# A change to a kernel

A Trainium2 kernel in raw Bass. Each change is traced through the code before it is run; then its result is given, and at the end why.

## The inputs

From the reference program:

~~~python
kernel_name = 'mk_seq_postln_d1_jaxref_r8_c4c50a'
~~~

The reference program's inputs, by name, type and shape:

~~~text
L0_attn_x: float32 [2, 1024, 256]
L0_attn_w_aq: float32 [4, 4, 256, 128]
L0_attn_w_ak: float32 [4, 256, 128]
L0_attn_w_av: float32 [4, 256, 128]
L0_attn_w_ao: float32 [4, 4, 128, 256]
L0_ffn_gate_w: float32 [256, 64]
L0_ffn_bias: float32 [64]
L0_ffn_w_gate: float32 [64, 256, 96]
L0_ffn_w_up: float32 [64, 256, 96]
L0_ffn_w_down: float32 [64, 96, 256]
L0_ffn_ws_gate: float32 [256, 96]
L0_ffn_ws_up: float32 [256, 96]
L0_ffn_ws_down: float32 [96, 256]
~~~

## The kernel

This version passes the check below. Parts that the changes do not touch are left out, as marked.

~~~python
from contextlib import ExitStack
import numpy as np
import concourse.bass as bass
from concourse import mybir
ALU = mybir.AluOpType
ACT = mybir.ActivationFunctionType
AX_X = mybir.AxisListType.X
F32 = mybir.dt.float32
F32R = mybir.dt.float32r
BF16 = mybir.dt.bfloat16
U32 = mybir.dt.uint32
P = 128
B, T, M = 2, 1024, 256
G, H, D = 4, 4, 128
NT = T // P
TILES = B * NT
MC = M // P
HD = H * D
NEG = -1e30
EPS = 1e-5
E, K, F = 64, 6, 96
EG, KG = 8, 4
SCALE = 2.5
CAP = 2 * (256 * K // E)
PAIRS = E // 2
HOMES = 28
SLOT_CUTS = (0, 2, 8, 16, PAIRS)
SLOT_CHUNKS = len(SLOT_CUTS) - 1
CHUNK_AT = {n: g for g, n in enumerate(SLOT_CUTS[:-1])}
EB = 4
TURNS = 2
TABLES = 2 * TURNS
HALF = P // 2
TOKENS = B * T
TABLE = TOKENS + P
FINAL = 8
PER_ROW = TOKENS // P // FINAL
W_AT, T_AT, ROW = M, M + E, M + E + 4
FAR = 1.0e5
ABOVE, GONE = 1e30, -3e38
SLOTS = E * HALF
UNITS = TILES * G
HEADS = UNITS * H
PTB = 3
LAG = 2
RING = 3
XB = 3
POOL_TILES = range(4, NT)
BLOCKS = ["K", "V", 0, 1, 2, 3]
SPLIT_AT = {("xt", 0): ["K"], ("qkt", 0, "K"): [0], ("qkt", 0, 0): [1, "V"], ("score", 0, 0): [2, 3]}
BLOCKS_IN_TURN = [n for names in SPLIT_AT.values() for n in names]
def blocks(u):
    return u // G % NT + 1
BETWEEN = [
    (("qkt", 1), 0, (1, 0, 0, 0)),
    (("proj", 2), 0, (2, 1, 1, 1)),
    (("qkt", 2), 0, (6, 5, 4, 4)),
    (("proj", 3), 0, (6, 6, 5, 5)),
    (("qkt", 3), 0, (8, 8, 8, 8)),
    (("xt",), 1, (6, 7, 7, 6)),
    (("proj", "K"), 1, (10, 9, 9, 9)),
    (("qkt", "K"), 1, (12, 11, 11, 11)),
    (("proj", 0), 1, (12, 11, 12, 11)),
    (("qkt", 0), 1, (13, 13, 14, 14)),
    (("proj", 1), 1, (13, 13, 14, 14)),
    (("proj", "V"), 1, (14, 12, 14, 14)),
    (("pick", 6), -2, (1, 1, 0, 0)),
    (("pick", 7), -2, (1, 1, 1, 1)),
    (("count",), -2, (2, 1, 2, 2)),
    (("place",), -2, (3, 3, 3, 3)),
    (("outproj",), -1, (6, 7, 6, 6)),
# ... lines 72 to 84 left out
AT_START = [("qkt", "K"), ("proj", 0), ("qkt", 0), ("proj", 1), ("proj", "V")]
def schedule():
    seq, waiting = [], []
    def product():
        u, j = waiting.pop(0)
        seq.append(("pv", u, j))
        if j == blocks(u) - 1:
            seq.append(("omul", u))
    def lagging(n):
        u, h = divmod(n, H)
        for j in range(-(-h * blocks(u) // H), -(-(h + 1) * blocks(u) // H)):
            seq.append(("ptrans", u, j))
            waiting.append((u, j))
            if len(waiting) > LAG:
                product()
            yield j
    def drain(below):
        while waiting and waiting[0][0] < below:
            product()
    def misc(i, at):
        out = []
        for step, ahead, heads in BETWEEN:
            tile = i + ahead
            if heads[min(i % NT, len(heads) - 1)] != at or not 0 <= tile < TILES:
                continue
            if not (ahead == 1 and tile % NT == 0 and step in AT_START):
                out.append((step[0], tile) + step[1:])
        return out
    late = H + 1
    for n in range(HEADS):
        u, h = divmod(n, H)
        i, g = divmod(u, G)
        if n % (NT * G * H) == 0:
            if i == 0:
                seq += [("xt", 0), ("proj", 0, "K")]
            seq += [("qkt", i, "K"), ("proj", i, 0)]
            if i:
                for m in range(n - late, n):
                    for _ in lagging(m):
                        pass
                drain(u)
            seq += [("qkt", i, 0), ("proj", i, 1), ("proj", i, "V")]
        seq.append(("score", u, h))
        before = n - late
        first = True
        if before >= 0 and before // (NT * G * H) == n // (NT * G * H):
            for _ in lagging(before):
                if first:
                    seq.append(("exp", u, h))
                first = False
        if first:
            seq.append(("exp", u, h))
        if (g, h) == (1, 2):
            drain(i * G)
        seq += misc(i, n % (G * H))
    p = TILES - 1
    seq += [("pick", p - 1, 6), ("pick", p - 1, 7), ("count", p - 1), ("place", p - 1)]
    for m in range(HEADS - late, HEADS):
        for _ in lagging(m):
            pass
    drain(UNITS)
    seq += [(s, p) for s in ("outproj", "norm", "x1t", "rtr")] + [("pick", p, n) for n in range(8)]
    seq += [(s, p) for s in ("count", "place", "shared", "ht", "sd")]
    return seq
def by_pool(step):
    return step[1] % NT in POOL_TILES
RINGED = ("xt", "proj", "qkt", "ptrans", "outproj", "x1t", "rtr", "ht", "count", "sd")
def ring_places(seq):
    places, n = {}, 0
    for s in seq:
        if s[0] in RINGED:
            places[s] = (n % RING, n // RING)
            n += 1
    return places
SEQ = schedule()
PLACE = ring_places(SEQ)
PT_AT = {s[1:]: n for n, s in enumerate(s for s in SEQ if s[0] == "ptrans")}
PT_ALL = len(PT_AT)
PROJ_AT = {s[1:]: n for n, s in enumerate(s for s in SEQ if s[0] == "proj")}
ROPE_AT = {k: n for n, k in enumerate(k for k in PROJ_AT if k[1] != "V")}
QKT_AT = {s[1:]: n for n, s in enumerate(s for s in SEQ if s[0] == "qkt")}
assert [s[1:] for s in SEQ if s[0] == "qkt"] == list(ROPE_AT)
def build(nc, x, w_aq, w_ak, w_av, w_ao, gate_w, bias, w_gate, w_up, w_down, ws_gate, ws_up, ws_down,
          rope_cos, rope_sin, out):
    slot_rows = nc.dram_tensor("slot_rows", (E * HALF, ROW), F32, kind="Internal").ap()
    inverses = nc.dram_tensor("inverses", (2, P * H), F32, kind="Internal").ap()
    sums = nc.dram_tensor("sums", (TABLES * TABLE, M), F32, kind="Internal").ap()
    xf = x.rearrange("b t m -> (b t) m")
    of = out.rearrange("b t m -> (b t) m")
    with ExitStack() as ctx:
        def sb(name, shape, dt, where=ctx):
            return where.enter_context(nc.sbuf_tensor(name, shape, dt))
        def sem(name):
            return ctx.enter_context(nc.semaphore(name))
        ident = sb("ident", [P, P], F32)
        ident_bf = sb("ident_bf", [P, P], BF16)
        causal_bf = sb("causal_bf", [P, P], BF16)
        before_bf = sb("before_bf", [P, P], BF16)
        ones_bf = sb("ones_bf", [P, P], BF16)
        minus_half = sb("minus_half", [P, 1], F32)
        slots_left = sb("slots_left", [P, E], F32)
        row_base = sb("row_base", [P, PAIRS], F32)
        spare = sb("spare", [P, 1], F32)
        pool_cell = sb("pool_cell", [P, 1], F32)
        dve_cell = sb("dve_cell", [P, 1], F32)
        act_cell = sb("act_cell", [P, 1], F32)
        bias_sb = sb("bias_sb", [P, E], F32)
        blank = sb("blank", [P, ROW], F32)
        token = sb("token", [P, 1], F32)
        taken = sb("taken", [P, E], BF16)
        wr_hi = sb("wr_hi", [P, MC, 256], F32R)
        wr_lo = sb("wr_lo", [P, MC, 256], F32R)
        wsd_hi = sb("wsd_hi", [F, M], F32R)
        wsd_lo = sb("wsd_lo", [F, M], F32R)
        att = ExitStack()
        w_hi = sb("w_hi", [P, 6, H, MC, D], F32R, att)
        w_lo = sb("w_lo", [P, 6, H, MC, D], F32R, att)
        kt_hi = sb("kt_hi", [P, G, T], F32R, att)
        kt_lo = sb("kt_lo", [P, G, T], F32R, att)
        qt_hi = sb("qt_hi", [P, 2, HD], F32R, att)
        qt_lo = sb("qt_lo", [P, 2, HD], F32R, att)
        probs = sb("probs", [P, 2, H, T], F32, att)
        pt = sb("pt", [P, PTB, HD], F32, att)
        v_sb = sb("v_sb", [P, NT, G * D], F32, att)
        wo = sb("wo", [P, G * H, M], F32, att)
        ot = sb("ot", [P, G, HD], F32, att)
        cos_sb = sb("cos_sb", [P, NT, D // 2], F32, att)
        sin_sb = sb("sin_sb", [P, NT, D // 2], F32, att)
        x_sb = sb("x_sb", [P, XB, M], F32, att)
        xt_hi = sb("xt_hi", [P, MC, P], F32R, att)
        xt_lo = sb("xt_lo", [P, MC, P], F32R, att)
        q_cos = sb("q_cos", [P, H, 2, D // 2], F32, att)
        q_sin = sb("q_sin", [P, H, 2, D // 2], F32, att)
        q_rot = sb("q_rot", [P, H, 2, D // 2], F32, att)
        neg_max = sb("neg_max", [P, 8], F32, att)
        row_sum = sb("row_sum", [P, 2, H], F32, att)
        inv_sum = sb("inv_sum", [P, 2, H], F32, att)
        inv_row = sb("inv_row", [P, 2, HD], F32, att)
        row = sb("row", [P, 2, ROW], F32, att)
        y_sb = sb("y_sb", [P, M], F32, att)
        stats = sb("stats", [P, 6], F32, att)
        mean_var = sb("mean_var", [P, 2], F32, att)
        var_eps = sb("var_eps", [P, 1], F32, att)
        rstd = sb("rstd", [P, 1], F32, att)
        x1t_hi = sb("x1t_hi", [P, MC, P], F32R, att)
        x1t_lo = sb("x1t_lo", [P, MC, P], F32R, att)
        sig = sb("sig", [P, E + F], F32, att)
        hid = sb("hid", [P, F], F32, att)
        ht_hi = sb("ht_hi", [F, P], F32R, att)
        ht_lo = sb("ht_lo", [F, P], F32R, att)
        z_sb = sb("z_sb", [P, M], F32, att)
        biased = sb("biased", [P, E], F32, att)
        top2 = sb("top2", [P, EG, 8], F32, att)
        group = sb("group", [P, EG + KG], F32, att)
        group_top = sb("group_top", [P, 8], F32, att)
        group_left = sb("group_left", [P, EG + KG], F32, att)
        barred = sb("barred", [P, EG], F32, att)
        open_ = sb("open_", [P, E + 8 - K], F32, att)
        top8 = sb("top8", [P, 8], F32, att)
# ... lines 244 to 274 left out
        s_ps = ctx.enter_context(nc.psum_tensor("s_ps", [P, 2, T], F32))
        o_ps = ctx.enter_context(nc.psum_tensor("o_ps", [P, 512], F32))
        ring = ctx.enter_context(nc.psum_tensor("ring", [P, RING, 512], F32))
# ... lines 278 to 308 left out
        pv_done = sem("pv_done")
        inv_ready = sem("inv_ready")
        inv_stored = sem("inv_stored")
        inv_loaded = [sem(f"inv_loaded{n}") for n in range(2)]
        o_ready = sem("o_ready")
        attn_ready = sem("attn_ready")
# ... lines 315 to 352 left out
        def score_cols(n):
            few = blocks(n // H) <= 4
            start = 512 * (n // 2 % 2) if few else 0
            return slice(start, start + blocks(n // H) * P)
        def scores_used(n):
            few = blocks(n // H) <= 4 and (n < 2 or blocks((n - 2) // H) <= 4)
            return n - 3 if few else n - 1
        GATE_UP = 2 * 2 * MC * F
        def gate_up_weights(n, e, c):
            return wexp[:, n % HOMES, 0:GATE_UP].rearrange("p (e a c f) -> p e a c f", e=2, a=2, c=MC)[:, e, :, c, :]
        def down_weights(n, e):
            return wexp[0:F, n % HOMES, GATE_UP + e * M:GATE_UP + (e + 1) * M]
        def bytes_of(*tiles):
            return sum(int(np.prod(z.shape[1:])) * 4 for z in tiles)
# ... lines 367 to 372 left out
        PASSES = ((0, 0), (0, 1), (1, 0))
        def read(eng, step):
            r, turn = PLACE[step]
            eng.wait_ge(ring_read[r], turn + 1)
        def reader(ins, step):
            ins.then_inc(ring_read[PLACE[step][0]], 1)
        def bank(step):
            return ring[:, PLACE[step][0], :]
        def wide(ap, n):
            return ap.rearrange("p (a x) -> p a x", a=1).to_broadcast([P, n, ap.shape[1]])
        def used(eng, semaphore, n):
            if n > 0:
                eng.wait_ge(semaphore, n)
        def x_bank(n):
            return s_ps[:, 0, n % 2 * 512:n % 2 * 512 + MC * P]
        def gate_bank(n):
            return s_ps[:, 1, n % 2 * 512:n % 2 * 512 + 2 * F]
        def hidden_bank(n):
            return (o_ps[0:F, 0:P], ring[0:F, 2, 0:P])[n % 2]
        def down_bank(n):
            return ring[:, n % 2, 0:M]
        def sum_rows(c):
            if c % 2 == 1:
                return fsum[:, c, 0, :]
            return (ring[:, 0, :], ring[:, 1, :], ring[:, 2, :], o_ps[:, :])[c // 2]
# ... lines 398 to 402 left out
        def _(sp):
            def load_x(i):
                sp.dma_start(x_sb[:, i % XB, :], xf[i * P:(i + 1) * P, :]).then_inc(x_loaded[i % XB], 16)
            load_x(0)
            for name in BLOCKS_IN_TURN:
                n = BLOCKS.index(name)
                src = {"K": w_ak, "V": w_av}.get(name)
                src = w_aq[name] if src is None else src
                sp.dma_start(w_raw[:, n, :].rearrange("p (h y) -> p h y", h=H),
# ... lines 412 to 429 left out
            def load_pair(n):
                k = n % HOMES
                for a, w in enumerate((w_gate, w_up)):
                    dst = wexp[:, k, 0:GATE_UP].rearrange("p (e a y) -> p e a y", e=2, a=2)[:, :, a, :]
                    sp.dma_start(dst, w[2 * n:2 * n + 2, :, :].rearrange("e (p c) f -> p e (c f)", c=MC)
                                 ).then_inc(experts_loaded[k], 16)
                sp.dma_start(wexp[0:F, k, GATE_UP:].rearrange("f (e m) -> f e m", e=2),
                             w_down[2 * n:2 * n + 2, :, :].rearrange("e f m -> f e m")
                             ).then_inc(experts_loaded[k], 16)
            def homes_in(*tiles):
                return min(bytes_of(*tiles) // bytes_of_home, HOMES)
            def blank_sums(i):
                sp.dma_start(table_rows[i * P:(i + 1) * P, 1:, :],
                             blank[:, 0:M].rearrange("p (a r) -> p a r", a=1).to_broadcast([P, TABLES - 1, M])
                             ).then_inc(experts_blank, 16)
# ... lines 445 to 448 left out
            for s in SEQ:
                if s[0] == "xt" and 1 <= s[1] < TILES - 1:
                    i = s[1] + 1
                    if i >= XB:
                        sp.wait_ge(var_ready, i - XB + 1)
                    load_x(i)
                if s[0] == "proj" and s[2] == 3:
                    sp.wait_ge(proj_ready, PROJ_AT[s[1:]] + 1)
                    blank_sums(s[1])
                if s == ("proj", TILES - 1, 3):
                    sp.wait_ge(proj_ready, len(PROJ_AT))
                    for n in range(homes_in(w_hi, w_lo)):
                        load_pair(n)
                if s == ("outproj", TILES - 1):
                    for n in range(homes_in(w_hi, w_lo), homes_in(w_hi, w_lo, kt_hi, kt_lo, qt_hi, qt_lo, probs)):
                        if n == homes_in(w_hi, w_lo):
                            sp.wait_ge(scores_ready, HEADS)
                        if n == homes_in(w_hi, w_lo, kt_hi, kt_lo, qt_hi, qt_lo):
                            sp.wait_ge(ptrans_ready, PT_ALL)
                        load_pair(n)
                if s[0] == "ptrans" and s[2] == 0:
                    u = s[1]
                    sp.wait_ge(inv_ready, u + 1)
                    sp.dma_start(inverses[u % 2, :].rearrange("(h p) -> p h", h=H), inv_sum[:, u % 2, :],
                                 allow_slow_non_contiguous=True).then_inc(inv_stored, 16)
                    sp.wait_ge(inv_stored, 16 * (u + 1))
                    used(sp, o_ready, u - 1)
                    sp.dma_start(inv_row[:, u % 2, :],
                                 inverses[u % 2:u % 2 + 1, :].to_broadcast([P, P * H])
                                 ).then_inc(inv_loaded[u % 2], 16)
                if s[0] == "sd":
                    i = s[1]
                    read(sp, s)
                    sp.dma_start(sums[i * P:(i + 1) * P, :], z_sb[:, :]).then_inc(z_stored, 16)
            sp.wait_ge(z_stored, 16 * TILES)
            sp.wait_ge(attention_left, 1)
            for g in range(2):
                sp.wait_ge(srow_loaded[g], 16)
            for n in range(homes_in(w_hi, w_lo, kt_hi, kt_lo, qt_hi, qt_lo, probs), PAIRS):
                used(sp, dn_ready, n - HOMES + 1)
                load_pair(n)
            for n in range(TURNS):
                sp.wait_ge(erow_sent[n], 16 * (PAIRS // TURNS))
            for c in range(FINAL):
                for a in range(TABLES):
                    sp.dma_start(fsum[:, c, a, :], token_rows[a][:, c, :]).then_inc(fsum_loaded[c], 16)
# ... lines 495 to 499 left out
        def _(pool):
            own = [0]
            def link(ins):
                own[0] += 1
                ins.then_inc(pool_own, 1)
                pool.wait_ge(pool_own, own[0])
            link(pool.memset(ident[:, :], 0.0))
            link(pool.affine_select(out=ident[:, :], in_=ident[:, :], compare_op=ALU.not_equal, fill=1.0, base=0,
                                    pattern=[[-1, P]], channel_multiplier=1))
            pool.memset(pool_cell[:, :], 0.0).then_inc(ident_ready, 1)
            link(pool.memset(blank[:, :], 0.0))
            pool.memset(blank[:, T_AT:T_AT + 1], FAR).then_inc(const_ready, 1)
            link(pool.tensor_copy(ident_bf[:, :], ident[:, :]))
            link(pool.memset(causal_bf[:, :], 0.0))
            link(pool.affine_select(out=causal_bf[:, :], in_=causal_bf[:, :], compare_op=ALU.is_ge, fill=NEG, base=0,
                                    pattern=[[-1, P]], channel_multiplier=1))
            link(pool.memset(before_bf[:, :], 0.0))
            link(pool.affine_select(out=before_bf[:, :], in_=before_bf[:, :], compare_op=ALU.is_ge, fill=1.0, base=0,
                                    pattern=[[-1, P]], channel_multiplier=1))
            link(pool.memset(ones_bf[:, :], 1.0))
            link(pool.memset(minus_half[:, :], -0.5))
            link(pool.memset(taken[:, :], 0.0))
            link(pool.memset(row[:, :, :], 0.0))
            link(pool.memset(group[:, :], ABOVE))
            link(pool.memset(open_[:, :], ABOVE))
            link(pool.iota(slots_left[:, :], pattern=[[-HALF, E]], base=SLOTS, channel_multiplier=0,
                           allow_small_or_imprecise_dtypes=True))
            for e in range(2):
                link(pool.iota(row_base[e * HALF:(e + 1) * HALF, :], pattern=[[0, PAIRS // TURNS], [2 * TABLE, TURNS]],
                               base=e * TABLE, channel_multiplier=0, allow_small_or_imprecise_dtypes=True))
            link(pool.iota(spare[:, :], pattern=[[0, 1]], base=TOKENS, channel_multiplier=1,
                           allow_small_or_imprecise_dtypes=True))
            pool.iota(token[:, :], pattern=[[0, 1]], base=-P, channel_multiplier=1,
                      allow_small_or_imprecise_dtypes=True).then_inc(const_ready, 1)
            for s in SEQ:
                if s[0] == "proj" and s[2] != "V":
                    n = ROPE_AT[s[1:]]
                    read(pool, s)
                    if n >= 1:
                        pool.wait_ge(qkt_ready, n)
                    if by_pool(s):
                        i = s[1] % NT
                        raw = q_cos[:, :, :, :].rearrange("p h a d -> p (h a) d")
                        link(pool.tensor_tensor(q_sin[:, :, :, :].rearrange("p h a d -> p (h a) d"), raw,
                                                wide(sin_sb[:, i, :], 2 * H), ALU.mult))
                        link(pool.tensor_tensor(raw, raw, wide(cos_sb[:, i, :], 2 * H), ALU.mult))
                    pool.tensor_tensor(q_rot[:, :, 0, :], q_cos[:, :, 0, :], q_sin[:, :, 1, :], ALU.subtract)
                    pool.tensor_tensor(q_rot[:, :, 1, :], q_cos[:, :, 1, :], q_sin[:, :, 0, :], ALU.add
                                       ).then_inc(rot_ready, 1)
                if s[0] == "outproj":
                    pool.wait_ge(var_ready, s[1] + 1)
                    pool.tensor_tensor(rstd[:, :], var_eps[:, :], minus_half[:, :], ALU.pow).then_inc(rstd_ready, 1)
                if s[0] == "place":
                    i = s[1]
# ... lines 554 to 561 left out
            pool.wait_ge(experts_blank, 16 * (TILES + 1))
            pool.wait_ge(z_stored, 16 * TILES)
            for n in range(PAIRS):
                if n in CHUNK_AT:
                    pool.wait_ge(slots_known, CHUNK_AT[n] + 1)
                pool.wait_ge(erow_ready, n + 1)
                used(pool, erow_sent[n % TURNS], 16 * (n // TURNS))
                pool.indirect_dma_start(
                    sums[:, :], bass.IndirectOffsetOnAxis(ap=goal_u[:, n:n + 1], axis=0),
                    erow[:, n % EB, :], None, bounds_check=TABLES * TABLE - 1, oob_is_err=True, compute_op=ALU.add
                ).then_inc(erow_sent[n % TURNS], 16)
            for c in range(FINAL):
                pool.wait_ge(fvar_ready, c + 1)
                pool.tensor_tensor(frs[:, c, :], fve[:, c, :], minus_half[:, :].to_broadcast([P, PER_ROW]), ALU.pow
                                   ).then_inc(frs_ready, 1)
        @block.scalar
        def _(act):
            def split(hi, raw):
                return act.activation(hi, raw, ACT.Copy)
            for s in SEQ:
                for name in SPLIT_AT.get(s, []):
                    n = BLOCKS.index(name)
                    act.wait_ge(w_loaded[n], 16)
                    split(w_hi_f[:, n, :], w_raw[:, n, :]).then_inc(whi_ready[n], 1)
                if s == ("score", 0, 0):
                    act.wait_ge(wr_loaded, 48)
                    split(wr_hi[:, :, :], raw_r).then_inc(wmisc_hi_ready, 1)
                    act.wait_ge(wsd_loaded, 16)
                    split(wsd_hi[:, :], raw_d).then_inc(wmisc_hi_ready, 1)
                kind = s[0]
                if kind == "xt":
                    act.wait_ge(xt_ready, s[1] + 1)
                    if s[1] >= 1:
                        act.wait_ge(proj_ready, 6 * s[1])
                    split(xt_hi[:, :, :], bank(s)[:, 0:MC * P].rearrange("p (c t) -> p c t", c=MC)
                          ).then_inc(xt_hi_ready, 1)
                if kind == "proj" and s[2] == "V":
                    act.wait_ge(proj_ready, PROJ_AT[s[1:]] + 1)
                    if s[1] == NT:
                        act.wait_ge(pv_done, PT_ALL // B)
                    reader(act.activation(v_sb[:, s[1] % NT, :], bank(s), ACT.Copy), s)
                if kind == "proj" and s[2] != "V" and by_pool(s):
                    n = ROPE_AT[s[1:]]
                    act.wait_ge(proj_ready, PROJ_AT[s[1:]] + 1)
                    if n >= 1:
                        act.wait_ge(rot_ready, n)
                    reader(act.activation(q_cos[:, :, :, :].rearrange("p h a d -> p (h a d)"), bank(s), ACT.Copy), s)
                if kind == "qkt":
                    i, name = s[1:]
                    act.wait_ge(qkt_ready, QKT_AT[s[1:]] + 1)
# ... lines 612 to 622 left out
                if kind == "exp":
# ... lines 624 to 629 left out
                    else:
                        act.wait_ge(ptrans_ready, PT_AT[(u - 2, blocks(u - 2) - 1)] + 1)
                        act.wait_ge(inv_ready, u - 1)
                    act.activation(probs[:, u % 2, h, 0:blocks(u) * P], s_ps[:, n % 2, score_cols(n)], ACT.Exp,
                                   bias=neg_max[:, n % 8:n % 8 + 1],
                                   accum_out=row_sum[:, u % 2, h:h + 1]).then_inc(probs_ready, 1)
                if kind == "ptrans":
                    n = PT_AT[s[1:]]
                    act.wait_ge(ptrans_ready, n + 1)
                    if n >= PTB:
                        act.wait_ge(pv_done, n - PTB + 1)
                    reader(act.activation(pt[:, n % PTB, :], bank(s), ACT.Copy), s)
                if kind == "x1t":
                    act.wait_ge(x1t_ready, s[1] + 1)
                    if s[1] >= 1:
                        act.wait_ge(rtr_ready, s[1])
                    split(x1t_hi[:, :, :], bank(s)[:, 0:MC * P].rearrange("p (c t) -> p c t", c=MC)
                          ).then_inc(x1t_hi_ready, 1)
                if kind == "rtr":
                    act.wait_ge(rtr_ready, s[1] + 1)
                    if s[1] >= 1:
                        act.wait_ge(picked, s[1])
                    act.activation(sig[:, :], bank(s)[:, 0:E + F], ACT.Exp, scale=-1.0).then_inc(exp_ready, 1)
                if kind == "ht":
                    act.wait_ge(ht_ready, s[1] + 1)
                    if s[1] >= 1:
                        act.wait_ge(sd_ready, s[1])
                    split(ht_hi[:, :], bank(s)[0:F, 0:P]).then_inc(ht_hi_ready, 1)
            act.wait_ge(attention_left, 1)
            act.activation(act_cell[:, :], minus_half[:, :], ACT.Sigmoid)
            act.wait_ge(z_stored, 16 * TILES)
            for n in range(2):
                act.wait_ge(scattered[n], 8 * K * TILES)
            for g in range(SLOT_CHUNKS):
                a, b = SLOT_CUTS[g:g + 2]
                act.dma_start(srow[:, a:b, :], slot_rows[a * P:b * P, :].rearrange("(n p) r -> p n r", p=P)
                              ).then_inc(srow_loaded[g], 16)
            def slots_in(n):
                act.wait_ge(st_ready, n + 1)
                used(act, gu_ready, n - 1)
                act.activation(sxt[:, n % 2, :, :], x_bank(n).rearrange("p (c s) -> p c s", c=MC),
                               ACT.Copy).then_inc(sxt_ready, 1)
            def gate_sig(n):
                act.wait_ge(gu_ready, n + 1)
                used(act, hid_e_ready, n - 1)
                act.activation(gsig[:, n % 2, :], gate_bank(n)[:, 0:F], ACT.Sigmoid).then_inc(gsig_ready, 1)
            def rows_out(n):
                act.wait_ge(dn_ready, n + 1)
                if n in CHUNK_AT:
                    act.wait_ge(slots_known, CHUNK_AT[n] + 1)
                used(act, erow_sent[n % TURNS], 16 * ((n - EB) // TURNS + 1))
                act.activation(erow[:, n % EB, :], down_bank(n), ACT.Copy, scale=slot_w[:, n:n + 1]
                               ).then_inc(erow_ready, 1)
# ... lines 683 to 698 left out
        def _(pe):
            def begin(step):
                r, turn = PLACE[step]
                if turn >= 1:
                    pe.wait_ge(ring_read[r], turn)
            pe.wait_ge(ident_ready, 1)
            for s in SEQ:
                kind = s[0]
                if s == ("score", 0, 0):
                    pe.wait_ge(const_ready, 2)
                if kind in RINGED:
                    begin(s)
                if kind == "xt":
                    i = s[1]
                    pe.wait_ge(x_loaded[i % XB], 16 * (i // XB + 1))
# ... lines 714 to 716 left out
                    ins.then_inc(xt_ready, 1)
                if kind == "proj":
                    i, name = s[1:]
                    n = BLOCKS.index(name)
                    read(pe, ("xt", i))
                    pe.wait_ge(wlo_ready[n], 1)
                    for c in range(MC):
# ... lines 724 to 726 left out
                    ins.then_inc(proj_ready, 1)
                if kind == "qkt":
                    pe.wait_ge(rot_ready, QKT_AT[s[1:]] + 1)
                    for h in range(H):
                        ins = pe.transpose(bank(s)[:, h * P:(h + 1) * P],
                                           q_rot[:, h, :, :].rearrange("p a d -> p (a d)"), ident[:, :])
                    ins.then_inc(qkt_ready, 1)
                if kind == "score":
                    u, h = s[1:]
                    (i, g), n = divmod(u, G), u * H + h
                    read(pe, ("qkt", i, g))
                    if h == 0:
                        read(pe, ("qkt", i, "K"))
                    heads_done = scores_used(n)
                    if heads_done > 0:
# ... lines 742 to 745 left out
                    for a in range(0, width, 512):
# ... lines 747 to 751 left out
                        if last:
                            ins = pe.matmul(s_ps[:, n % 2, c + e - P:c + e], ident_bf[:, :], causal_bf[:, :],
                                            start=False, stop=True)
                    ins.then_inc(scores_ready, 1)
                if kind == "ptrans":
# ... lines 757 to 762 left out
                if kind == "pv":
# ... lines 764 to 766 left out
                    if g == 0 and j == blocks(u) - 1:
                        read(pe, ("proj", i, "V"))
                    if j == 0 and u >= 1:
                        pe.wait_ge(o_ready, u)
# ... lines 771 to 800 left out
                if kind == "count":
                    pe.wait_ge(chose_ready, s[1] + 1)
                    pe.matmul(bank(s)[:, 0:E], before_bf[:, :], chose[:, :], start=True, stop=False)
                    pe.matmul(bank(s)[:, 0:E], ones_bf[:, :], taken[:, :], start=False, stop=True
                              ).then_inc(count_ready, 1)
                if kind == "sd":
# ... lines 807 to 812 left out
            def slots_t(n):
                if n in CHUNK_AT:
                    pe.wait_ge(srow_loaded[CHUNK_AT[n]], 16)
                used(pe, sxt_ready, n - 1)
                xc = srow[:, n, 0:M].rearrange("t (p c) -> t c p", c=MC)
                for c in range(MC):
                    ins = pe.transpose(x_bank(n)[:, c * P:(c + 1) * P], xc[:, c, :], ident[:, :])
                ins.then_inc(st_ready, 1)
            def gate_up(n):
                pe.wait_ge(experts_loaded[n % HOMES], 48 * (n // HOMES + 1))
                pe.wait_ge(sxt_ready, n + 1)
                used(pe, hid_e_ready, n - 1)
                for e in range(2):
                    half = slice(e * HALF, (e + 1) * HALF)
                    for c in range(MC):
                        ins = pe.matmul(gate_bank(n)[half, :], sxt[:, n % 2, c, half], gate_up_weights(n, e, c),
                                        start=(c == 0), stop=(c == MC - 1))
                ins.then_inc(gu_ready, 1)
            def hidden_t(n):
                pe.wait_ge(hid_e_ready, n + 1)
                used(pe, hid_t_ready, n - 1)
                pe.transpose(hidden_bank(n), hid_e[:, n % 2, :], ident[:, :]).then_inc(htr_ready, 1)
            def down(n):
                pe.wait_ge(hid_t_ready, n + 1)
                used(pe, erow_ready, n - 1)
                for e in range(2):
                    half = slice(e * HALF, (e + 1) * HALF)
                    ins = pe.matmul(down_bank(n)[half, :], hid_t[:, n % 2, half], down_weights(n, e),
                                    start=True, stop=True)
                ins.then_inc(dn_ready, 1)
            for n in range(PAIRS + 2):
# ... lines 844 to 857 left out
                for a in range(TABLES):
                    ins = pe.matmul(sum_rows(c), ident[:, :], fsum[:, c, a, :], start=(a == 0), stop=(a == TABLES - 1))
                ins.then_inc(fsum_added, 1)
        @block.vector
        def _(dve):
            def low(lo, raw, hi):
                return dve.tensor_tensor(lo, raw, hi.bitcast(F32), ALU.subtract)
            links = [0]
            def later(ins):
                links[0] += 1
                ins.then_inc(dve_own, 1)
            def settled():
                dve.wait_ge(dve_own, links[0])
            def after(ins):
                later(ins)
                settled()
            def each(ap, n):
                return ap.rearrange("p (x a) -> p x a", a=1).to_broadcast([P, ap.shape[1], n])
            dve.wait_ge(const_ready, 2)
            for s in SEQ:
                for name in SPLIT_AT.get(s, []):
                    n = BLOCKS.index(name)
                    dve.wait_ge(whi_ready[n], 1)
                    low(w_lo_f[:, n, :], w_raw[:, n, :], w_hi_f[:, n, :]).then_inc(wlo_ready[n], 1)
                if s == ("score", 0, 0):
                    dve.wait_ge(wmisc_hi_ready, 2)
                    low(wr_lo[:, :, :], raw_r, wr_hi[:, :, :]).then_inc(wmisc_lo_ready, 1)
                    low(wsd_lo[:, :], raw_d, wsd_hi[:, :]).then_inc(wmisc_lo_ready, 1)
                    dve.wait_ge(wmisc_lo_ready, 2)
                kind = s[0]
                if kind == "xt":
                    dve.wait_ge(xt_hi_ready, s[1] + 1)
                    reader(low(xt_lo[:, :, :], bank(s)[:, 0:MC * P].rearrange("p (c t) -> p c t", c=MC),
                               xt_hi[:, :, :]), s)
                if kind == "proj" and s[2] != "V" and not by_pool(s):
                    i, n = s[1], ROPE_AT[s[1:]]
                    dve.wait_ge(proj_ready, PROJ_AT[s[1:]] + 1)
                    if n >= 1:
                        dve.wait_ge(rot_ready, n)
                    if n == 0:
                        dve.wait_ge(table_loaded, 32)
                    src = bank(s).rearrange("p (x d) -> p x d", d=D // 2)
                    dve.tensor_tensor(q_cos[:, :, :, :].rearrange("p h a d -> p (h a) d"), src,
                                      wide(cos_sb[:, i % NT, :], 2 * H), ALU.mult)
                    reader(dve.tensor_tensor(q_sin[:, :, :, :].rearrange("p h a d -> p (h a) d"), src,
                                             wide(sin_sb[:, i % NT, :], 2 * H), ALU.mult), s)
                if kind == "qkt":
                    i, name = s[1:]
                    dve.wait_ge(qk_hi_ready, QKT_AT[s[1:]] + 1)
                    if name == "K":
                        kt_cols = slice(i % NT * P, (i % NT + 1) * P)
                        reader(low(kt_lo[:, :, kt_cols], bank(s).rearrange("p (g t) -> p g t", g=G),
                                   kt_hi[:, :, kt_cols]), s)
                    else:
                        u = i * G + name
                        reader(low(qt_lo[:, u % 2, :], bank(s), qt_hi[:, u % 2, :]), s)
                if kind == "score":
                    u, h = s[1:]
                    n = u * H + h
                    dve.wait_ge(scores_ready, n + 1)
                    dve.tensor_reduce(neg_max[:, n % 8:n % 8 + 1], s_ps[:, n % 2, score_cols(n)], AX_X, ALU.max,
                                      negate=True).then_inc(max_ready, 1)
                if kind == "ptrans" and s[2] == 0:
                    u = s[1]
                    dve.wait_ge(probs_ready, H * (u + 1))
                    used(dve, inv_stored, 16 * (u - 1))
                    dve.reciprocal(inv_sum[:, u % 2, :], row_sum[:, u % 2, :]).then_inc(inv_ready, 1)
                if kind == "omul":
                    u = s[1]
                    i, g = divmod(u, G)
                    dve.wait_ge(inv_loaded[u % 2], 16 * (u // 2 + 1))
                    dve.wait_ge(pv_done, PT_AT[(u, blocks(u) - 1)] + 1)
                    if i >= 1:
                        dve.wait_ge(attn_ready, i)
                    dve.tensor_tensor(ot[:, g, :], o_ps[:, :], inv_row[:, u % 2, :], ALU.mult).then_inc(o_ready, 1)
                if kind == "outproj":
                    i = s[1]
                    dve.wait_ge(attn_ready, i + 1)
                    reader(dve.tensor_tensor(y_sb[:, :], bank(s)[:, 0:M], x_sb[:, i % XB, :], ALU.add), s)
                    read(dve, s)
                    after(dve.bn_stats(stats[:, :], y_sb[:, :]))
                    after(dve.bn_aggr(mean_var[:, :], stats[:, :]))
                    dve.tensor_scalar(var_eps[:, :], mean_var[:, 1:2], EPS, None, ALU.add).then_inc(var_ready, 1)
                if kind == "norm":
                    i = s[1]
                    dve.wait_ge(rstd_ready, i + 1)
                    if i >= 2:
                        dve.wait_ge(scattered[i % 2], 16 * K * (i // 2))
                    dve.tensor_scalar(row[:, i % 2, 0:M], y_sb[:, :], mean_var[:, 0:1], rstd[:, 0:1],
                                      ALU.subtract, ALU.mult).then_inc(x1_ready, 1)
                    after(dve.tensor_scalar(token[:, :], token[:, :], float(P), None, ALU.add))
                    dve.tensor_copy(row[:, i % 2, T_AT:T_AT + 1], token[:, :])
                if kind == "x1t":
# ... lines 951 to 953 left out
                if kind == "rtr":
                    dve.wait_ge(exp_ready, s[1] + 1)
                    if s[1] >= 1:
                        dve.wait_ge(ht_ready, s[1])
                    after(dve.tensor_scalar(sig[:, :], sig[:, :], 1.0, None, ALU.add))
                    later(dve.reciprocal(sig[:, 0:E], sig[:, 0:E]))
                if kind == "shared":
                    rtr = ("rtr", s[1])
                    after(dve.reciprocal(sig[:, E:], sig[:, E:]))
                    after(dve.tensor_tensor(hid[:, :], bank(rtr)[:, E:E + F], sig[:, E:], ALU.mult))
                    reader(dve.tensor_tensor(hid[:, :], bank(rtr)[:, E + F:E + 2 * F], hid[:, :], ALU.mult), rtr)
                if kind == "pick":
                    i, part = s[1:]
                    settled()
                if kind == "pick" and part == 0:
                    if i == 0:
                        dve.wait_ge(bias_loaded, 16)
                    after(dve.tensor_tensor(biased[:, :], sig[:, 0:E], bias_sb[:, :], ALU.add))
                    for n in range(EG - 1):
                        dve.max(top2[:, n, :], biased[:, n * 8:(n + 1) * 8])
                    later(dve.max(top2[:, EG - 1, :], biased[:, E - 8:]))
                if kind == "pick" and part == 1:
                    after(dve.tensor_tensor(group[:, 0:EG], top2[:, :, 0], top2[:, :, 1], ALU.add))
                    later(dve.max(group_top[:, :], group[:, :]))
                if kind == "pick" and part == 2:
# ... lines 979 to 985 left out
                if kind == "pick" and part == 5:
                    after(dve.max(top8[:, :], open_[:, :]))
                    later(dve.match_replace(left[:, :], top8[:, :], open_[:, :], GONE))
                if kind == "pick" and part == 6:
# ... lines 990 to 994 left out
                if kind == "pick" and part == 7:
                    dve.scalar_tensor_tensor(chose_s[:, :], left[:, 0:E], GONE, sig[:, 0:E], ALU.is_equal, ALU.mult
                                             ).then_inc(picked, 1)
                    dve.wait_ge(picked, i + 1)
                    after(dve.tensor_reduce(top_sum[:, :], chose_s[:, :], AX_X, ALU.add))
                    after(dve.reciprocal(top_inv[:, :], top_sum[:, :]))
                    dve.tensor_scalar(row[:, i % 2, W_AT:W_AT + E], chose_s[:, :], top_inv[:, 0:1], SCALE,
                                      ALU.mult, ALU.mult)
# ... lines 1003 to 1015 left out
                if kind == "place":
                    i = s[1]
                    read(dve, ("count", i))
                    with nc.allow_low_precision("at most one a tile"):
                        dve.tensor_tensor(taken[:, :], taken[:, :], chose[:, :], ALU.add)
                    after(dve.tensor_tensor(ahead[:, :], ahead[:, :], fits[:, :], ALU.mult))
                    after(dve.max(slot8[:, :], ahead[:, :]))
                    dve.tensor_scalar(slot_u[:, i % 2, :], slot8[:, :], -1.0, float(SLOTS), ALU.mult, ALU.add
                                      ).then_inc(placed, 1)
# ... lines 1025 to 1027 left out
            def step(ins):
                links[0] += 1
                ins.then_inc(exp_own, 1)
                dve.wait_ge(exp_own, links[0])
            def slots_of(g):
                a, b = SLOT_CUTS[g:g + 2]
                flat = srow[:, :, :].rearrange("p n r -> p (n r)")
                dve.wait_ge(srow_loaded[g], 16)
                for e in range(2):
                    half, first = slice(e * HALF, (e + 1) * HALF), a * ROW + W_AT + 2 * a + e
                    dve.tensor_copy(slot_w[half, a:b], flat[half, first:first + (b - a - 1) * (ROW + 2) + 1:ROW + 2])
                step(dve.scalar_tensor_tensor(goal_u[:, a:b], srow[:, a:b, T_AT], spare[:, 0:1], row_base[:, a:b],
                                              ALU.min, ALU.add))
                dve.tensor_copy(dve_cell[:, :], spare[:, :]).then_inc(slots_known, 1)
            def gated(n):
                dve.wait_ge(gsig_ready, n + 1)
                used(dve, htr_ready, n - 1)
                step(dve.tensor_tensor(gact[:, n % 2, :], gate_bank(n)[:, 0:F], gsig[:, n % 2, :], ALU.mult))
                dve.tensor_tensor(hid_e[:, n % 2, :], gate_bank(n)[:, F:], gact[:, n % 2, :], ALU.mult
                                  ).then_inc(hid_e_ready, 1)
            def hidden_in(n):
                dve.wait_ge(htr_ready, n + 1)
                used(dve, dn_ready, n - 1)
                dve.tensor_copy(hid_t[:, n % 2, :], hidden_bank(n)).then_inc(hid_t_ready, 1)
            for n in range(PAIRS + 1):
# ... lines 1053 to 1059 left out
            def add(ins):
                links[0] += 1
                ins.then_inc(fin_own, 1)
                dve.wait_ge(fin_own, links[0])
            def shift(c):
                dve.wait_ge(frs_ready, c + 1)
                dve.scalar_tensor_tensor(nmr[:, c, :], fmv[:, c, :, 0], -1.0, frs[:, c, :], ALU.mult, ALU.mult
                                         ).then_inc(nmr_ready, 1)
            def spread(c):
                for r in range(PER_ROW):
                    ins = dve.bn_stats(fstats[:, r, :], sum_rows(c)[:, r * M:(r + 1) * M])
                add(ins)
                for r in range(PER_ROW):
                    ins = dve.bn_aggr(fmv[:, c, r, :], fstats[:, r, :])
                add(ins)
                dve.tensor_scalar(fve[:, c, :], fmv[:, c, :, 1], EPS, None, ALU.add).then_inc(fvar_ready, 1)
# ... lines 1076 to 1086 left out
_INS = ["L0_attn_x", "L0_attn_w_aq", "L0_attn_w_ak", "L0_attn_w_av", "L0_attn_w_ao", "L0_ffn_gate_w", "L0_ffn_bias",
        "L0_ffn_w_gate", "L0_ffn_w_up", "L0_ffn_w_down", "L0_ffn_ws_gate", "L0_ffn_ws_up", "L0_ffn_ws_down"]
def rope_tables():
    half = D // 2
    freqs = np.power(10000.0, -np.arange(half) / half).astype(np.float32)
    angles = (np.arange(T, dtype=np.float32)[:, None] * freqs[None, :]).astype(np.float64)
    scale = float(D) ** -0.25
    return (np.cos(angles) * scale).astype(np.float32), (np.sin(angles) * scale).astype(np.float32)
def kernel(**inputs):
# ... lines 1096 to 1101 left out
    for name, a in [(n, np.ascontiguousarray(inputs[n])) for n in _INS] + [("rope_cos", cos), ("rope_sin", sin)]:
        arrays[f"in_{name}_dram"] = a
        args.append(nc.dram_tensor(f"in_{name}_dram", a.shape, _mybir.dt.from_np(a.dtype), kind="ExternalInput").ap())
    args.append(nc.dram_tensor("out_0_dram", (B, T, M), F32, kind="ExternalOutput").ap())
# ... lines 1106 to 1109 left out
~~~

## The check

Each version is built for the chip and then run in the instruction-level simulator with its race detector on. The run must end, and the outputs must be finite and agree with the reference within bounds. A version can fail by a data race, a semaphore race, a deadlock, NaN or inf, wrong values, a read of memory that it has not written, or a refusal by the build. The simulator fills memory that was never written with NaN and refuses most reads of bytes that still belong to an earlier tile.

## Change 1, to the kernel above

~~~diff
--- before.py
+++ after.py
@@ -47,8 +47,11 @@
 XB = 3
 POOL_TILES = range(4, NT)
 BLOCKS = ["K", "V", 0, 1, 2, 3]
-SPLIT_AT = {("xt", 0): ["K"], ("qkt", 0, "K"): [0], ("qkt", 0, 0): [1, "V"], ("score", 0, 0): [2, 3]}
-BLOCKS_IN_TURN = [n for names in SPLIT_AT.values() for n in names]
+HIGH_AT = {("xt", 0): ["K"], ("proj", 0, "K"): [0], ("proj", 0, 0): [1], ("qkt", 0, "K"): ["V", 2, 3]}
+LOW_AT = {("xt", 0): ["K"], ("proj", 0, "K"): [0], ("proj", 0, 0): [1], ("qkt", 0, "K"): ["V"], ("proj", 0, 1): [2],
+          ("score", 0, 0): [3]}
+MISC_AT = ("score", 0, 2)
+BLOCKS_IN_TURN = [n for names in HIGH_AT.values() for n in names]
 def blocks(u):
     return u // G % NT + 1
 BETWEEN = [
@@ -116,14 +119,15 @@
         i, g = divmod(u, G)
         if n % (NT * G * H) == 0:
             if i == 0:
-                seq += [("xt", 0), ("proj", 0, "K")]
-            seq += [("qkt", i, "K"), ("proj", i, 0)]
+                seq += [("xt", 0), ("proj", 0, "K"), ("proj", 0, 0), ("qkt", 0, "K"), ("proj", 0, 1), ("qkt", 0, 0),
+                        ("proj", 0, "V")]
             if i:
+                seq += [("qkt", i, "K"), ("proj", i, 0)]
                 for m in range(n - late, n):
                     for _ in lagging(m):
                         pass
                 drain(u)
-            seq += [("qkt", i, 0), ("proj", i, 1), ("proj", i, "V")]
+                seq += [("qkt", i, 0), ("proj", i, 1), ("proj", i, "V")]
         seq.append(("score", u, h))
         before = n - late
         first = True
@@ -187,7 +191,6 @@
         spare = sb("spare", [P, 1], F32)
         pool_cell = sb("pool_cell", [P, 1], F32)
         dve_cell = sb("dve_cell", [P, 1], F32)
-        act_cell = sb("act_cell", [P, 1], F32)
         bias_sb = sb("bias_sb", [P, E], F32)
         blank = sb("blank", [P, ROW], F32)
         token = sb("token", [P, 1], F32)
@@ -218,8 +221,9 @@
         q_rot = sb("q_rot", [P, H, 2, D // 2], F32, att)
         neg_max = sb("neg_max", [P, 8], F32, att)
         row_sum = sb("row_sum", [P, 2, H], F32, att)
-        inv_sum = sb("inv_sum", [P, 2, H], F32, att)
+        inv_sum = sb("inv_sum", [P, 2, 32], F32, att)
         inv_row = sb("inv_row", [P, 2, HD], F32, att)
+        inv_t = sb("inv_t", [P, 2, 32], F32, att)
         row = sb("row", [P, 2, ROW], F32, att)
         y_sb = sb("y_sb", [P, M], F32, att)
         stats = sb("stats", [P, 6], F32, att)
@@ -469,9 +473,10 @@
                 if s[0] == "ptrans" and s[2] == 0:
                     u = s[1]
                     sp.wait_ge(inv_ready, u + 1)
-                    sp.dma_start(inverses[u % 2, :].rearrange("(h p) -> p h", h=H), inv_sum[:, u % 2, :],
-                                 allow_slow_non_contiguous=True).then_inc(inv_stored, 16)
-                    sp.wait_ge(inv_stored, 16 * (u + 1))
+                    for a in range(P // 32):
+                        sp.dma_start(inverses[u % 2, :].rearrange("(h a q) -> a h q", h=H, q=32)[a, :, :],
+                                     inv_t[32 * a:32 * a + H, u % 2, :]).then_inc(inv_stored, 16)
+                    sp.wait_ge(inv_stored, 64 * (u + 1))
                     used(sp, o_ready, u - 1)
                     sp.dma_start(inv_row[:, u % 2, :],
                                  inverses[u % 2:u % 2 + 1, :].to_broadcast([P, P * H])
@@ -520,6 +525,7 @@
             link(pool.memset(minus_half[:, :], -0.5))
             link(pool.memset(taken[:, :], 0.0))
             link(pool.memset(row[:, :, :], 0.0))
+            link(pool.memset(inv_sum[:, :, :], 1.0))
             link(pool.memset(group[:, :], ABOVE))
             link(pool.memset(open_[:, :], ABOVE))
             link(pool.iota(slots_left[:, :], pattern=[[-HALF, E]], base=SLOTS, channel_multiplier=0,
@@ -579,11 +585,11 @@
             def split(hi, raw):
                 return act.activation(hi, raw, ACT.Copy)
             for s in SEQ:
-                for name in SPLIT_AT.get(s, []):
+                for name in HIGH_AT.get(s, []):
                     n = BLOCKS.index(name)
                     act.wait_ge(w_loaded[n], 16)
                     split(w_hi_f[:, n, :], w_raw[:, n, :]).then_inc(whi_ready[n], 1)
-                if s == ("score", 0, 0):
+                if s == MISC_AT:
                     act.wait_ge(wr_loaded, 48)
                     split(wr_hi[:, :, :], raw_r).then_inc(wmisc_hi_ready, 1)
                     act.wait_ge(wsd_loaded, 16)
@@ -656,7 +662,6 @@
                         act.wait_ge(sd_ready, s[1])
                     split(ht_hi[:, :], bank(s)[0:F, 0:P]).then_inc(ht_hi_ready, 1)
             act.wait_ge(attention_left, 1)
-            act.activation(act_cell[:, :], minus_half[:, :], ACT.Sigmoid)
             act.wait_ge(z_stored, 16 * TILES)
             for n in range(2):
                 act.wait_ge(scattered[n], 8 * K * TILES)
@@ -875,11 +880,11 @@
                 return ap.rearrange("p (x a) -> p x a", a=1).to_broadcast([P, ap.shape[1], n])
             dve.wait_ge(const_ready, 2)
             for s in SEQ:
-                for name in SPLIT_AT.get(s, []):
+                for name in LOW_AT.get(s, []):
                     n = BLOCKS.index(name)
                     dve.wait_ge(whi_ready[n], 1)
                     low(w_lo_f[:, n, :], w_raw[:, n, :], w_hi_f[:, n, :]).then_inc(wlo_ready[n], 1)
-                if s == ("score", 0, 0):
+                if s == MISC_AT:
                     dve.wait_ge(wmisc_hi_ready, 2)
                     low(wr_lo[:, :, :], raw_r, wr_hi[:, :, :]).then_inc(wmisc_lo_ready, 1)
                     low(wsd_lo[:, :], raw_d, wsd_hi[:, :]).then_inc(wmisc_lo_ready, 1)
@@ -920,8 +925,9 @@
                 if kind == "ptrans" and s[2] == 0:
                     u = s[1]
                     dve.wait_ge(probs_ready, H * (u + 1))
-                    used(dve, inv_stored, 16 * (u - 1))
-                    dve.reciprocal(inv_sum[:, u % 2, :], row_sum[:, u % 2, :]).then_inc(inv_ready, 1)
+                    used(dve, inv_stored, 64 * (u - 1))
+                    after(dve.reciprocal(inv_sum[:, u % 2, 0:H], row_sum[:, u % 2, :]))
+                    dve.transpose(inv_t[:, u % 2, :], inv_sum[:, u % 2, :]).then_inc(inv_ready, 1)
                 if kind == "omul":
                     u = s[1]
                     i, g = divmod(u, G)
~~~

### Trace

1. The hunks, in order.
- `SPLIT_AT` becomes `HIGH_AT` (ScalarE), `LOW_AT` (VectorE) and `MISC_AT`. Load order becomes K, 0, 1, V, 2, 3. Touches `w_hi`, `w_lo`, `whi_ready`, `wlo_ready`.
- Tile 0 opens with xt, proj K, proj 0, qkt K, proj 1, qkt 0, proj V. Touches `q_cos`, `q_sin`, `q_rot`, `rot_ready`, `qkt_ready`, `ring_read`, `ROPE_AT`.
- `act_cell` is removed.
- `inv_sum` grows to [P, 2, 32]; `inv_t` [P, 2, 32] is new.
- SP: four stores from `inv_t` into `inverses`, `inv_stored` counted by 64.
- Pool: `memset(inv_sum, 1.0)`.
- ScalarE: splits keyed by `HIGH_AT` and `MISC_AT`.
- ScalarE: the Sigmoid into `act_cell` is removed.
- VectorE: lows keyed by `LOW_AT` and `MISC_AT`.
- VectorE: reciprocal into `inv_sum[..., 0:H]`, then `transpose` into `inv_t`.

2. Indices of the new opening. Ring places (bank, turn): xt (0,0), proj K (1,0), proj 0 (2,0), qkt K (0,1), proj 1 (1,1), qkt 0 (2,1), proj V (0,2). `ROPE_AT` is K=0, 0=1, 1=2, then 2=3 and 3=4. The qkt order is K, 0, then `(("qkt", 1), 0, (1, 0, 0, 0))`. The assertion that both orders agree holds, and tiles after 0 keep their sequence.

3. Can the opening deadlock? TensorE runs xt, proj K (needs `wlo_ready` K), proj 0 (needs `wlo_ready` 0), then qkt K, which needs `ring_read[0] >= 1` from VectorE's xt low and `rot_ready >= 1`. VectorE runs low K, xt low, low 0, proj K products, low 1, then proj 0 products behind `dve.wait_ge(rot_ready, n)` with n=1. Pool runs proj K (reads `ring_read[1] >= 1`, raises `rot_ready` to 1), then proj 0 behind `pool.wait_ge(qkt_ready, n)` with n=1, which qkt K supplies.

4. The next round. TensorE's proj 1 needs `ring_read[1] >= 1` and `wlo_ready` 1, both already given, and it is issued before qkt 0. qkt 0 needs `ring_read[2] >= 1` from VectorE's proj 0 products and `rot_ready >= 2`. VectorE does low V, qkt K low, low 2, then proj 1 products at `rot_ready >= 2`, then qkt 0 low. Pool raises `rot_ready` to 2 after `qkt_ready >= 1`; its proj 1 waits for `qkt_ready >= 2`. proj V needs `ring_read[0] >= 2`, given by the qkt K low. ScalarE's weight splits wait only on `w_loaded`. No cycle forms among the printed waits.

5. Are the single rope buffers still guarded with two projections in a row? VectorE overwrites `q_cos` and `q_sin` for step n only after `rot_ready >= n`, raised by Pool's second read of step n-1. Pool overwrites `q_rot` only after `qkt_ready >= n`. Both waits go by rope index, so the reordering leaves them sound.

6. Where does `w_raw` live, and do the moved splits meet another writer? Its allocation and those of `raw_r` and `raw_d` are in left-out lines. The low of block 3 stays at `("score", 0, 0)`, the other blocks move earlier or one step, and each low waits on `whi_ready[n]`, each projection on `wlo_ready[n]`. The misc split moves later, from score (0,0) to score (0,2), past the first `exp` writes into `probs`. Whether the staging shares bytes with `probs` is decided by lines left out. On VectorE `wmisc_hi_ready >= 2` comes from ScalarE, which before that point waits on exp (0,0), exp (0,1) and qkt 1. Their VectorE inputs, the maxima of heads 0 and 1 among them, precede score (0,2) in `SEQ`, so that wait is met.

7. The transpose. The Trainium skill, page "VectorE: DVE Perf Modes", states that the VectorE transpose works on independent 32×32 blocks, SBUF to SBUF. A [128, 32] fp32 operand is four such blocks, giving `inv_t[32a+h, q] = inv_sum[32a+q, h]`. The store writes `inverses[h*128 + a*32 + q]` from `inv_t[32a+h, q]`, both sides [4, 32], which is the inverse for token p = 32a+q and head h. The old layout `(h p)` was h*128+p, the same address. Columns 4 to 31 of `inv_sum` hold 1.0 from the linked memset, which precedes the last `const_ready` increment that `dve.wait_ge(const_ready, 2)` awaits, so nothing unwritten is read. `after(...)` orders the reciprocal before the transpose; `settled()` counts by `links[0]` and absorbs the extra increment.

8. Reuse of `row_sum`. ScalarE's `act.wait_ge(inv_ready, u - 1)` now waits on the transpose of unit u-2, which itself started after that unit's reciprocal completed. The guard is later than before and still covers the read.

9. SP's count on `inv_stored`. Unit u issues four stores of 16 and waits for 64(u+1): 64 for u=0, 128 for u=1, 2048 for u=31, 4096 for u=63. SP issues nothing for u+1 until that total is reached, so each of its waits is the full sum of everything issued. The four stores write disjoint 128-byte runs.

10. VectorE's count: `used(dve, inv_stored, 64 * (u - 1))`. u=2 waits for 64, the stores of unit 0, which read `inv_t[:, 0, :]` about to be rewritten. u=3 waits for 128, u=63 for 3968. Can unit u-1's stores be in flight and fill the count? The Trainium skill, page "DMA: Bandwidth & Descriptors", warns that in-flight DMAs sharing a semaphore can meet a wait early. Here unit u-1's stores are issued after `sp.wait_ge(inv_stored, 64 * (u + 1))` of unit u-2 has passed at 64(u-1). The value reaches that number only through the stores of units 0 to u-2, so the wait has one meaning. That same wait, through `inv_ready` and the store, places the earlier transpose's read of `inv_sum[:, u % 2]` before the new reciprocal.

11. Reuse of `inverses[u % 2]`. The store of unit u overwrites what the broadcast load of unit u-2 read. SP passed `used(sp, o_ready, u - 2)` in unit u-1's block, which covers omul u-3 only. omul u-2 waits on `inv_loaded`, and the question is whether it precedes ptrans (u,0) on VectorE. With `LAG = 2` and tile 0 (one block per unit), pv u-2 is emitted right after ptrans (u,0), so omul u-2 follows it there; from two blocks up it precedes. For tile 0 the products are instead spaced: ptrans 0, 1 wait in the list, ptrans 2 releases pv 0. This ordering and its waits are untouched by the diff, but four stores now follow the load. SP's `used(sp, o_ready, u - 1)` comes after the stores, so for u=2, 3 no printed wait orders the load before them; `drain(i * G)` does not help in tile 0. The hazard has the same bytes and the same edges as the single store had, so the change adds no new unordered pair; how the detector treats it is a residual doubt.

12. The removed Sigmoid carried no wait and no increment; `act_cell` had no printed reader. The tensors' own sizes grow by 224 + 256 - 4 = 476 bytes per partition; the total cannot be formed from the printed lines.

13. Weighing. No printed line yields a certain fault. The possible ones, in order met: staging aliasing at the later misc split (unseen), then the `inverses` reuse of step 11, which predates the change. The riskiest new access is the transpose rewriting `inv_t[:, u % 2, :]` while four stores read it, closed by `used(dve, inv_stored, 64 * (u - 1))`. The forecast is a pass.

Verdict before the run: it passes the check (chance of passing: 66 in 100).

### Result

The version failed with a data race.

~~~text
RaceCondition: Single-core race (core 0)
WRITE(inverses) without proper synchronization with prior op READ(inverses) that updates inv_loaded0 to 16, but this WRITE only waited on inv_loaded0 >= 0. Both are SDMA packets (numbered per (queue, engine) ring, over the whole run, in the order their producers registered them): prior is packets on HWDGE queue of SP (qSPDynamicHW) engines 0,1,2,3,4,5,6,7,8,9,10,11,12,13,14,15 (#22 on engine 0); current is packets on HWDGE queue of SP (qSPDynamicHW) engines 0,1,2,3 (#30 on engine 0): the two DMAs spray these bytes over their engines differently (or the simulator does not know which engine move [cut]
Prior Instruction I-77 :  SP DMACopy wait:S[inv_stored]>=64 out=[dt.float32@inv_row_set:[[1024, 128], [1, 512]]] in=[dt.float32@inverses_set:[[0, 128], [1, 512]]] queue=qSPDynamicHW mode=Copy oob_is_err=True cce_op=AluOpType.bypass single_packet=False ant_dge_precooked=True  update:S[inv_loaded0]+=16
Current Instruction I-89 :  SP DMACopy wait:S[inv_ready]>=3 out=[dt.float32@inverses_set:[[128, 4], [1, 32]]] in=[dt.float32@inv_t_set:[[64, 4], [1, 32]]] queue=qSPDynamicHW mode=Copy oob_is_err=True cce_op=AluOpType.bypass single_packet=False ant_dge_precooked=True  update:S[inv_stored]+=16
~~~

## Trying a fix

Step 11 found the pair: unit 0's load (I-77) reads `inverses[0]` on engines 0-15, and unit 2's store (I-89, `inv_ready` >= 3) overwrites it. What the change alters is the spray: the new store uses engines 0-3, so ring order no longer covers the reads. SP must wait on `inv_loaded0`.

~~~diff
--- before.py
+++ after.py
@@ -474,4 +474,5 @@
                     u = s[1]
                     sp.wait_ge(inv_ready, u + 1)
+                    used(sp, inv_loaded[u % 2], 16 * (u // 2))
                     for a in range(P // 32):
                         sp.dma_start(inverses[u % 2, :].rearrange("(h a q) -> a h q", h=H, q=32)[a, :, :],
~~~

Unit 2 waits for 16, unit 3 for 16 on the other semaphore, unit 63 for 496: exactly all earlier loads of that parity, already issued by SP, so no cycle arises. The next increment is issued after the wait. No bytes are added. The four stores of a unit stay disjoint, and unit 0 passed through them. What remains is a later fault hidden by this one, such as staging reuse in lines left out. Chance of passing: 90 in 100.

The patched version passed the check.

The run confirms that waiting for the full load count removes the race and that the check finds no other fault behind it; the patched version was not run on a chip. The patch cures the fault: a unit's stores now start only after the load two units earlier has fully landed. One reading needs correcting: "so ring order no longer covers the reads". Every engine of that load reads the whole row, so the old store's own ring order never sufficed.

## Why change 1 failed

The rule comes from the Trainium skill, page "DMA: Bandwidth & Descriptors". A DMA uses k engines, set by its outer dims. An engine's increment lands after that engine's earlier writes, and the sequencer adds 16 − k at once.

The old store had 128 rows outermost, so k = 16. SP's wait for unit 1's store (`inv_stored` ≥ 32) thus also covered the earlier load on every engine, and the checker likely credited this. With k = 4 that wait, now for 128, says nothing about engines 4 to 15.

By that page a chip is exposed too: a late engine could copy unit 2's inverses into unit 0's `inv_row`. How often is not run.

The trace in hindsight. Step 11 found the pair ("no printed wait orders the load before them") and then dismissed it: "the same bytes and the same edges as the single store had, so the change adds no new unordered pair". It assumed the old kernel had no protection to lose, and never computed the engine count of either store. The printed shapes give it: 128 partitions before, `32 * a:32 * a + H` (4) after, as step 7's own "[4, 32]" shows. Step 13 repeated the error with "predates the change".

Step 11's range is also short. `("omul", 2)` follows `("ptrans", 4, 0)`, so u = 4 lacks the wait too, as do u = 34 to 36; the patch covers them all. Step 1's "Load order becomes K, 0, 1, V, 2, 3" names no change, since the old `SPLIT_AT` gave that same order, and step 6 has every block but 3 move although K's split and low both stay at `("xt", 0)`. The other possible fault, staging aliasing at `MISC_AT`, stands unchanged in the patched version, which passed.

To carry over. When a change alters the outer dim of a DMA, recompute its engine count and recheck every buffer reuse that is not ordered by the earlier DMA's own semaphore, either waited on directly or through an engine that waited on it. Among the DMAs of one SP or ACT queue, a wait on a later, narrower DMA covers only the engines that DMA uses.
